# A change to a kernel

A Trainium2 kernel in raw Bass. Each change is traced through the code before it is run; then its result is given, and at the end why.

## The inputs

From the reference program:

~~~python
kernel_name = 'mk_xattn_ffn_d1_seqx_r8_4c5127'
~~~

The reference program's inputs, by name, type and shape:

~~~text
x: float32 [32, 64, 256]
ctx_2048: float32 [32, 64, 256]
L0_xattn_ln_w: float32 [256]
L0_xattn_ln_b: float32 [256]
L0_xattn_wq: float32 [2048, 256]
L0_xattn_wq_scale: float32 []
L0_xattn_q_in_scale: float32 [256]
L0_xattn_wqx: float32 [2048, 256]
L0_xattn_wqx_scale: float32 []
L0_xattn_qx_in_scale: float32 [256]
L0_xattn_wk: float32 [1024, 256]
L0_xattn_wk_scale: float32 []
L0_xattn_k_in_scale: float32 [256]
L0_xattn_wv: float32 [1024, 256]
L0_xattn_wv_scale: float32 []
L0_xattn_v_in_scale: float32 [256]
L0_xattn_w_kv_x: float32 [2048, 256]
L0_xattn_qln_w: float32 [128]
L0_xattn_qln_b: float32 [128]
L0_xattn_kln_w: float32 [128]
L0_xattn_kln_b: float32 [128]
L0_xattn_qxln_w: float32 [128]
L0_xattn_qxln_b: float32 [128]
L0_xattn_kxln_w: float32 [128]
L0_xattn_kxln_b: float32 [128]
L0_xattn_wproj: float32 [256, 4096]
L0_xattn_proj_w_scale: float32 []
L0_xattn_proj_in_scale: float32 []
L0_xattn_proj_smooth: float32 [4096]
L0_ffn_router_w: float32 [256, 8]
L0_ffn_w1: float32 [8, 256, 1024]
L0_ffn_w2: float32 [8, 512, 256]
L0_ffn_w_gate: float32 [256, 1024]
L0_ffn_w_up: float32 [256, 1024]
L0_ffn_w_down: float32 [1024, 256]
~~~

## The kernel

This version passes the check below. Parts that the changes do not touch are left out, as marked.

~~~python
from contextlib import ExitStack
import concourse.bass as bass
from concourse import mybir
F32 = mybir.dt.float32
F16 = mybir.dt.float16
BF16 = mybir.dt.bfloat16
U16 = mybir.dt.uint16
U32 = mybir.dt.uint32
I32 = mybir.dt.int32
ALU = mybir.AluOpType
ACT = mybir.ActivationFunctionType
AX = mybir.AxisListType
# ... lines 13 to 35 left out
E, F, SF = 8, 512, 1024
FK = F // P
ET = (2 * T + E * (P - 1)) // P
TURN = 4
# ... lines 40 to 43 left out
ROW = 2 * H + 4
# ... lines 45 to 56 left out
def build(nc, x, ctxT, cols, w_all, wprojT,
# ... lines 58 to 60 left out
    with ExitStack() as top:
# ... lines 62 to 73 left out
        xbuf = nc.dram_tensor("xbuf", [ET * P, ROW // 2], U32, kind="Internal").ap()
# ... lines 75 to 80 left out
        zero = sb("zero", [P, TURN - 1, ROW], F16)
        x_rows = xbuf.rearrange("(t p) d -> p t d", p=P)
        xbuf16 = xbuf.bitcast(F16)
        n3 = zero[:, 0, 0:2 * H].bitcast(F32)
        rowbuf = nc.dram_tensor("rowbuf", [P, NT, H], U32, kind="Internal").ap()
# ... lines 86 to 109 left out
        names = ("share_set aT_done aTh_done aTl_done wst_in1 wst_in0 w16_in0 "
# ... lines 111 to 115 left out
                 "mx_done sum_done rc_done clip_done pool_ve ve3 rs3 rw_in zero_set xbuf_zero "
# ... lines 117 to 131 left out
        with ExitStack() as ph:
# ... lines 133 to 185 left out
            w16 = [rows16(catq[:, n, :, :].rearrange("p a b -> p (a b)")) for n in range(2)]
            w16 += [rows16(flat(cat16[:, :, :]).bitcast(F16)), rows16(nst[:, 0:HC * H // 2].bitcast(F16))]
            w32 = [rows16(xhl[:, n // 2, n % 2, :].bitcast(F32)) for n in range(4)]
            v16 = [rows16(p[:, n, :, :].rearrange("p a b -> p (a b)").bitcast(F16))
                   for p in (prob, probT) for n in range(2)]
            cstage = wproj[:, :, :].rearrange("p a b -> p (a b)").bitcast(F32)
            CTX = ((0, 1), (1, 4), (4, 8), (8, 12), (12, NT))
            def ctx_part(ap, n):
                a, b = CTX[n]
                return ap[:, a:b, :, :].rearrange("p t k c -> p (t k c)")
            def ctx_source(n):
                a, b = CTX[n]
                return cstage[:, a * KT * P:b * KT * P]
            b_w = (b_o[0], b_o[1], b_acc)
            b_sum = b_pt
            ORDER = ((0, 1, 2, 3),) * 4
            PARTS = (JK, JQ, JV, JQX)
            PAIR = ((0, 0), (0, 1), (1, 0), (1, 1), (0, 2), (0, 3), (1, 2), (1, 3))
            SLOTS = PAIR + tuple((t, r) for t in range(2, NT) for r in range(4))
            UNITS = tuple((g, n) for g in (0, 1) for n in range(8)) \
                + tuple((g, n) for group in ((2, 3, 4, 5), (0, 1, 6, 7)) for g in (2, 3) for n in group)
            PREP = 7
            ROWS = -5
            SHARED_SLOT = 57
            def group_of(g, m):
                return 8 * (g // 2) + ((g % 2) if m == 0 else 6 + g % 2 if m == 3 else 1 + 2 * (g % 2) + m)
            def is_wide(g, m):
                return g >= 2 and m in (0, 3)
            def wide_index(g, m):
                return 2 * (g - 2) + m // 3
            def group_rows(g, m):
                return w_all[group_of(g, m), :, :].rearrange("d (h i) -> d h i", i=H)
            def unit_number(g, m, k):
                return UNITS.index((g, 2 * ORDER[g].index(m) + k))
            def place16(g, m):
                if g == 0:
                    return w16[m], "w16_in%d" % m, 16
                if g == 1:
                    return v16[m], "v16_in%d" % m, 16
                n = 2 * (g - 2) + m - 1
                return w16[n], "w16_in%d" % n, 32
            def scaled(t):
                return 4 * t if t < 2 else t + 6
            def scaled_halves(t):
                return 4 * t if t < 2 else 2 * t + 4
            def wide(ap, n):
                return ap.unsqueeze(2).to_broadcast([P, ap.shape[1], n])
            def row_slot(t, part):
                return SLOTS.index((t, 3)) + 2 + part + (1 if t == 0 and part == 2 else 0)
            def run_slots(eng, steps, between, behind):
                for N in range(-3, 4 * NT + 4):
                    if N in between:
                        between[N]()
                    for ahead, step, *label in steps:
                        if ahead == PREP:
                            if 8 <= N + ahead < 4 * NT:
                                step(eng, (N + ahead) // 4, (N + ahead) % 4)
                        elif ahead == ROWS:
                            for t in range(NT):
                                for part in range(3):
                                    if N == row_slot(t, part):
                                        step(eng, t, part)
                        elif 0 <= N + ahead < 4 * NT:
                            step(eng, N + ahead)
                        if label:
                            behind.get((N, label[0]), lambda: None)()
            def store_rows(sp, t):
                sp.wait_ge(s["xn_done"], t + 1)
                sp.dma_start_transpose(xhl[:, :, :, t * P:(t + 1) * P].rearrange("p a k t -> p (a k) t"), xr[:, :])\
                    .then_inc(s["xh_in"], 16)
                sp.dma_start(rowbuf[:, t, :], xr[:, :].bitcast(U32)).then_inc(s["row_out"], 16)
            def attention_sync(sp):
                sp.dma_start(col[:, :], cols).then_inc(s["cols_in"], 16)
                sp.dma_start(x_sb[:, 0:4, :], x_t[:, 0:4, :]).then_inc(s["x_in0"], 16)
                sp.wait_ge(s["v16_in1"], 16)
                sp.dma_start(cstage, ctxT).then_inc(s["ctx_in"], 16)
                for c in range(1, 4):
                    sp.dma_start(x_sb[:, 4 * c:4 * c + 4, :], x_t[:, 4 * c:4 * c + 4, :]).then_inc(s[f"x_in{c}"], 16)
                for g in (2, 3):
                    for m in (0, 3):
# ... lines 266 to 279 stand in the diff
                def step(pe, N):
                    i, r = SLOTS[N]
                    n, kind, u = 4 * N + c, r // 2, r % 2
                    after(pe, "raw_done", n - 1)
                    if c != 1:
                        after(pe, "sq_done", NN * N + max(c - 1, 0))
                    o = b_pj[c % 2][:, :]
                    at = (u, 2 + 2 * u, 3 + 2 * u, 6 + u)[c] * BANK
                    if kind == 1 and c in (0, 3):
                        terms = ((ctxh, w_hi), (ctxh, w_lo), (ctxl, w_hi))
                    else:
                        j = (JK, JQ, JQ, JV)[c] if kind == 0 else JQX
                        terms = ((j, w_hi), (j, w_lo))
                    if i < 2 and r == 0 and c in (0, 1, 3):
                        pe.wait_ge(s["xq_done"], 4 * i + (1, 2, 0, 3)[c])
                    if i < 2 and r == 2 and c == 1:
                        pe.wait_ge(s["xq_done"], 4 * i + 4)
                    if i >= 2 and r == 0 and c == 0:
                        pe.wait_ge(s["xq_done"], scaled(i) + 1)
                    if i == 0:
                        pe.wait_ge(s["wlo_done"], unit_number(r, c, KT - 1) + 1)
                    if i < 2 and r == 2 and c == 0:
                        pe.wait_ge(s["ctxl_done"], i + 1)
                    for k in range(KT):
                        for n_, (a, w) in enumerate(terms):
                            x = xq_all[:, ring(i), k, a, :] if isinstance(a, int) else a[:, bass.ds(i, 1), k, :].rearrange("p a t -> p (a t)")
                            last = pe.matmul(o, x, w[kind][:, k, at:at + BANK],
                                             start=(k == 0 and n_ == 0), stop=(k == KT - 1 and n_ == len(terms) - 1))
                    last.then_inc(s["proj_done"], 1)
                return step
            def pe_transpose(c):
                def step(pe, N):
                    m = NN * N + c
                    if c == 0:
                        pe.wait_ge(s["norm0_done"], N + 1)
                    else:
                        pe.wait_ge(s["norm_done"], 2 * N + c)
                    after(pe, "tev_done", m)
                    for hd in range(HC):
                        if c == 0:
                            o = b_tr[:, hd * P:(hd + 1) * P]
                        else:
                            o = b_tr[:, :].rearrange("p (g b h s) -> p g b h s", b=2, h=HPG,
                                                     s=S)[:, hd // HPG, :, hd % HPG, :]
                        last = pe.transpose(o, nrm[:, c, hd * P:(hd + 1) * P], ident[:, :])
                    last.then_inc(s["t_done"], 1)
                return step
            def pe_scores(pe, N):
                r = SLOTS[N][1]
                pe.wait_ge(s["tev_done"], NN * N + NN)
                after(pe, "sub_done", N)
                for g in range(GU):
                    for b in range(2):
                        for h in range(HPG):
                            rows = slice(h * S, (h + 1) * S)
                            last = pe.matmul(b_sc[rows, (g * 2 + b) * S:(g * 2 + b + 1) * S], qT[:, r % 2, g * 2 + b, rows],
                                             kT[:, r % 2, g, b * S:(b + 1) * S], start=True, stop=True)
                last.then_inc(s["sc_done"], 1)
            def pe_probT(pe, N):
                r = SLOTS[N][1]
                pe.wait_ge(s["pn_done"], N + 1)
                after(pe, "ptev_done", N)
                for t in range(2, NT):
                    if N == 4 * t - PREP:
                        pe.wait_ge(s["lnt_done"], KT * (t + 1))
                if N == 0:
                    pe.wait_ge(s["lnt_done"], KT * 2)
                if N == SHARED_SLOT + 1:
                    pe.wait_ge(s["wsc_step"], 1)
                for g in range(GU):
                    last = pe.transpose(b_pt[:, g * P:(g + 1) * P], flat(prob[:, r % 2, 2 * g:2 * g + 2, :]), ident[:, :])
                last.then_inc(s["pt_done"], 1)
            def pe_values(pe, N):
                r = SLOTS[N][1]
                if N == 0:
                    pe.wait_ge(s["wlo_done"], len(UNITS))
                pe.wait_ge(s["ptev_done"], N + 1)
                pe.wait_ge(s["raw_done"], 4 * N + 4)
                after(pe, "cev_done", N)
                for g in range(GU):
# ... lines 360 to 580 left out
            def dve_scale_chain(dve, n, at, sums):
# ... lines 582 to 584 left out
                dve.tensor_scalar(wshift[:, at].bitcast(U32), whalf[:, at].bitcast(U32), 1, None, ALU.logical_shift_right)\
                    .then_inc(s["wsc_step"], 1)
                dve.wait_ge(s["wsc_step"], 5 * n + 2)
                dve.tensor_scalar(wroot[:, at].bitcast(U32), wshift[:, at].bitcast(U32), EXPONENT, None, ALU.bitwise_and)\
# ... lines 589 to 640 left out
            def pool_rows(pool, t, part):
                if part:
                    return
                if isinstance(t, int) and t == 0:
                    pool.wait_ge(s["xbuf_zero"], 16 * -(-ET // (TURN - 1)))
# ... lines 646 to 801 left out
            def attention_vector(dve, tail):
# ... lines 803 to 821 left out
                dve.tensor_scalar(shift4[:, :].bitcast(U32), half4[:, :].bitcast(U32), 1, None, ALU.logical_shift_right)\
                    .then_inc(s["sstep"], 1)
                dve.wait_ge(s["sstep"], 2)
                dve.tensor_scalar(root4[:, :].bitcast(U32), shift4[:, :].bitcast(U32), EXPONENT, None, ALU.bitwise_and)\
# ... lines 826 to 865 left out
                def context_scale_end():
# ... lines 867 to 869 left out
                    dve.tensor_scalar(shift2[:, :].bitcast(U32), half2[:, :].bitcast(U32), 1, None, ALU.logical_shift_right)\
                        .then_inc(s["ctx_step"], 1)
                    dve.wait_ge(s["ctx_step"], 2)
                    dve.tensor_scalar(root2[:, :].bitcast(U32), shift2[:, :].bitcast(U32), EXPONENT, None, ALU.bitwise_and)\
# ... lines 874 to 970 left out
            def attention_gpsimd(pool):
# ... lines 972 to 1009 left out
                pool.memset(zero[:, :, :], 0.0).then_inc(s["zero_set"], 1)
                pool.wait_ge(s["zero_set"], 1)
                pool.iota(zero[:, :, 2 * H:2 * H + 2].bitcast(I32), pattern=[[P, TURN - 1], [0, 1]], base=T, channel_multiplier=1)\
                    .then_inc(s["zero_set"], 1)
# ... lines 1014 to 1017 left out
        pos = sb("pos", [P, 2, NT], U32, moe)
# ... lines 1019 to 1026 left out
        with ExitStack() as ph:
# ... lines 1028 to 1044 left out
            top8, idx8 = (w2h[:, E - 2, n * 2 * P:(n + 1) * 2 * P].bitcast(dt).rearrange("p (t e) -> p t e", e=E)
                          for n, dt in ((0, F32), (1, U32)))
# ... lines 1047 to 1076 left out
            gT = [w[:, :].bitcast(F16).rearrange("p (m r) -> p m r", r=TURN * P) for w in stage]
            def turned(t, m):
                return gT[t // TURN % len(gT)][:, m, t % TURN * P:(t % TURN + 1) * P]
# ... lines 1080 to 1100 left out
            def piece(n):
                at = stage[n % 3][:, :], s[f"wst_in{n % 3}"], 16 * (n // 3) + 16
                if n < 4:
                    j, half = n % 2, slice(n // 2 * SF // 2, (n // 2 + 1) * SF // 2)
                    src, *came = at
                    return (src.rearrange("p (k f) -> p k f", k=KT), *came), j, \
                        *(w[:, :].rearrange("p (k f) -> p k f", k=KT)[:, :, half] for w in sw[j])
# ... lines 1108 to 1129 left out
            def _(sp):
                attention_sync(sp)
                sp.wait_ge(s["proj_done"], 4 * (4 * NT - 2))
                for n in range(NPC):
# ... lines 1134 to 1139 left out
                    if n == 6:
# ... lines 1141 to 1143 left out
                        sp.dma_start(xn[:, :, 0:2 * H].bitcast(U32), rowbuf).then_inc(s["rows_in"], 16)
# ... lines 1145 to 1148 left out
                def turn_rows(q):
                    a, b = TURN * q, min(TURN * q + TURN, ET)
                    if q >= len(gT):
                        sp.wait_ge(s["eh_done"], TURN * (q - len(gT)) + TURN)
                    sp.dma_start_transpose(gT[q % len(gT)][:, :, 0:(b - a) * P], xbuf16[a * P:b * P, 0:2 * H])\
                        .then_inc(s[f"xg_in{q % 4}"], 16)
                def rows_meta(q):
                    a, b = TURN * q, min(TURN * q + TURN, ET)
                    if q >= NT // TURN:
                        sp.wait_ge(s["y_out"], 16 * (TURN * q - NT + TURN))
                    sp.dma_start(xn[:, a % NT:a % NT + b - a, 2 * H:ROW].bitcast(U32), x_rows[:, a:b, H:ROW // 2])\
# ... lines 1160 to 1162 left out
                for q in range(NT // TURN):
                    rows_meta(q)
                store_group(sp, NGT - 1)
                for t in range(LAST):
# ... lines 1167 to 1170 left out
                    if t % TURN == TURN - 1 and TURN * (t // TURN + len(gT)) < ET:
                        turn_rows(t // TURN + len(gT))
                    if t % TURN == TURN - 1 and t // TURN >= NT // TURN - 2 and TURN * (t // TURN + 2) < ET:
                        rows_meta(t // TURN + 2)
            @block.gpsimd
            def _(pool):
# ... lines 1177 to 1186 left out
                for slot in range(2):
# ... lines 1188 to 1190 left out
                    for t in range(NT):
                        pool.wait_ge(s["gu_done"], (NT * slot + t) // 2 + 14)
                        pool.indirect_dma_start(xbuf[:, :],
                                                bass.IndirectOffsetOnAxis(ap=pos[:, slot, t:t + 1], axis=0),
                                                xn[:, t, :].bitcast(U32), None).then_inc(s["scattered"], 16)
# ... lines 1196 to 1207 left out
                for t in range(ET):
                    if t % TURN == 0:
# ... lines 1210 to 1221 left out
            def _(pe):
                def first(t, e):
                    n = t % 2
                    if t % TURN == 0:
                        pe.wait_ge(s[f"xg_in{t // TURN % 4}"], 16 * (t // NT + 1))
# ... lines 1227 to 1462 left out
            def _(dve):
# ... lines 1464 to 1486 left out
                def indices(half):
                    for t in range(NT // 2 * half, NT // 2 * (half + 1)):
# ... lines 1489 to 1552 left out
                def landings():
# ... lines 1554 to 1558 left out
                    link(dve.scalar_tensor_tensor(estep[:, TURN - 1:ET:TURN], eidx[:, TURN - 1:ET:TURN], float(E),
                                                  estep[:, TURN - 1:ET:TURN], ALU.is_ge, ALU.max))
# ... lines 1561 to 1595 left out
                def low_x(t):
                    if t % TURN == 0:
                        dve.wait_ge(s[f"xm_in{t // TURN % 4}"], 16 * (t // NT + 1))
# ... lines 1599 to 1668 left out
def kernel(**inputs):
# ... lines 1670 to 1701 left out
    dense = [half for pair in zip(halves(w_gate), halves(w_up)) for half in pair]
# ... lines 1703 to 1708 left out
    out = nc.dram_tensor("out_0", (T + (TURN - 1) * P, H), F32, kind="ExternalOutput").ap()
# ... lines 1710 to 1712 left out
~~~

## The check

Each version is built for the chip and then run in the instruction-level simulator with its race detector on. The run must end, and the outputs must be finite and agree with the reference within bounds. A version can fail by a data race, a semaphore race, a deadlock, NaN or inf, wrong values, a read of memory that it has not written, or a refusal by the build. The simulator fills memory that was never written with NaN and refuses most reads of bytes that still belong to an earlier tile.

## Change 1, to the kernel above

~~~diff
--- before.py
+++ after.py
@@ -266,14 +266,16 @@
                         n = wide_index(g, m)
                         sp.dma_start(w32[n], group_rows(g, m)).then_inc(s[f"w32_in{n}"], 16)
                 sp.dma_start(rw[:, :, :], router.rearrange("(k p) e -> p k e", p=P)).then_inc(s["rw_in"], 16)
-                sp.wait_ge(s["zero_set"], 2)
-                for a in range(0, ET, TURN - 1):
-                    b = min(a + TURN - 1, ET)
-                    sp.dma_start(x_rows[:, a:b, :], zero[:, 0:b - a, :].bitcast(U32)).then_inc(s["xbuf_zero"], 16)
                 sp.wait_ge(s["wc_done"], 8 * 4)
                 for n in range(NPC):
                     after(sp, "wsq_done", n)
                     sp.dma_start(nst[:, :], ffw[n, :, :]).then_inc(s["nst_in"], 16)
+                    if n == 0:
+                        sp.wait_ge(s["zero_set"], 2)
+                    half = 7 * (TURN - 1)
+                    for a in range(n * half, min(n * half + half, ET), TURN - 1):
+                        b = min(a + TURN - 1, ET)
+                        sp.dma_start(x_rows[:, a:b, :], zero[:, 0:b - a, :].bitcast(U32)).then_inc(s["xbuf_zero"], 16)
                     if n % 2 and n > 2:
                         store_rows(sp, n // 2 - 1)
             def pe_project(c):
~~~

### Trace

1. The diff has one hunk, in `attention_sync` on the SP queue.
   - Removed: the wait `zero_set` >= 2 and the loop of zeroing DMAs from `zero` into `x_rows`, which stood between the `rw` load and the wait `wc_done` >= 32.
   - Added: inside `for n in range(NPC)`, after the `nst` load, the same wait at n == 0 and part of the same loop for each n, counted on `xbuf_zero`. New name: `half`. No shape, bank or buffer changes.

2. Are all chunks still issued? `CTX` ends in `(12, NT)` and `x_sb` is loaded for 16 tiles, so NT = 16 and T = 2048. ET = (4096 + 8*127)//128 = 5112//128 = 39. The step is TURN - 1 = 3.
   - Before: a = 0, 3, ..., 36, which is 13 DMAs.
   - n = 0: `range(0, min(21, 39), 3)` gives 0..18, 7 DMAs covering tiles 0 to 20.
   - n = 1: `range(21, min(42, 39), 3)` gives 21..36, 6 DMAs. The last has b = 39.
   - n = 2: `range(42, 39, 3)` is empty, and so is every later trip.
   The sum is 13, with no overlap and no gap. `if n == 6` in the later NPC loop shows that NPC exceeds 2.

3. Does the count meet its wait? Pool waits for `16 * -(-ET // (TURN - 1))` = 16*13 = 208. Seven DMAs give 112 and six more give 96, total 208. Only the full sum meets the wait, so 208 means that every DMA has landed, even though they share one semaphore and can complete out of order.

4. Is `zero` initialised before it is read? Pool does the memset (+1), waits for 1, then the iota (+1). SP waits for 2 at n == 0, before its first zeroing DMA. The n = 1 DMAs follow on the same queue, so the sequencer has already passed that wait. The `nst` load placed ahead of it does not touch `zero`.

5. Is `zero` overwritten while the later DMAs still read it? `n3` is `zero[:, 0, 0:2 * H]`, a scratch view of the same bytes. `pool_rows` at t == 0 waits for 208 before going on, which includes the n = 1 group. The use of `n3` itself is in left-out lines, but the guard keeps the same total meaning as before.

6. Can the scatter into `xbuf` overtake the zeroing? The `indirect_dma_start` calls into `xbuf` are issued by Pool in its own stream, after `attention_gpsimd` and so behind the 208 wait. `rows_meta` and `turn_rows` on SP come later still. DRAM order is therefore held by completion, not by queue position.

7. Can the new position close a cycle? Pool reaches the wait at `row_slot(0, 0)` = SLOTS.index((0, 3)) + 2 = 5 + 2 = 7. SP must by then pass `wc_done` >= 32 and, for the second group, `wsq_done` >= 1.
   - `UNITS` has 16 + 16 = 32 entries. `pe_values` at N == 0 already needs `wlo_done` >= 32, so weight preparation belongs before the slot 0 values and does not depend on Pool's slot 7 row work. The `wc_done` increments themselves are left out.
   - `wsq_done` >= 1 needs piece 0, whose `nst` load is now issued before any zeroing wait. Its load cannot hang on `xbuf_zero`.

8. At which slot is piece 0 squared? Those lines are left out. The printed pacing helps: at n = 2t + 3 SP runs `store_rows(t)`, waiting for `xn_done` >= t + 1, and part 2 of row t falls at slot 4t + 7 for t >= 2. That is two pieces per four slots. With about 30 pieces this places piece m near slot 2m, so piece 0 falls near the start, ahead of 7. The piece count is inferred, so a late first square on Pool or on an engine held by Pool remains the open risk.

9. Does `store_rows(0)` enter a cycle? It is at n = 3, after both zeroing groups have been issued. Row 0's part 2 is at slot 5 + 2 + 2 + 1 = 10, but it is SP's own order that counts: SP waits in `store_rows(0)` only after all 13 DMAs are issued, so Pool's 208 can be met. That closes it.

10. Is the wait on `zero_set` a new block for SP? Pool's two increments stand in the same place, and SP previously waited for them even before `wc_done`. The move relaxes this wait; nothing SP issues before it depends on the zeroing.

11. Legality: the DMA operands are textually the same, from SBUF to DRAM, with matching 32-bit dtypes. `half`, `a` and `b` are local to the function.

12. Weighing: counts, coverage and the guard on `zero` all hold. The riskiest access is the n = 1 read of `zero` against the later `n3` scratch, closed by Pool's wait for 208. The residual doubt is a deadlock through `wsq_done` >= 1 at Pool's slot 7, which the printed pacing makes unlikely. The forecast is a pass.

Verdict before the run: it passes the check (chance of passing: 79 in 100).

### Result

The version passed the check. It also gave the right result on a Trainium2 chip.

## Why change 1 passed

A near version deadlocked:

~~~text
DeadlockException: Deadlock detected!
simulate(): machine quiescent with 9 timeline(s) still parked — deadlock:
  Core 0: PL waits for SP, SP waits for DVE, DVE waits for ACT, ACT waits for PL.
  Core 0: PL is stuck at I-614 (EventSemaphore, just before kernel.py:649): xbuf_zero (Sem180) is 64 and must be >= 208. SP I-82 (DMACopy, kernel.py:277) would add 16, but comes 3 instructions after I-78, where SP is stuck; 8 more instructions would add to it.
  Core 0: SP is stuck at I-78 (DmaTransposeAnt, kernel.py:254): xn_done (Sem192) is 0 and must be >= 1. DVE I-16276 (TensorScalarPtr, kernel.py:543) would add 1, but DVE is stuck at it; 15 more instructions would add to it.
[cut]
~~~

From that version to this one:

~~~diff
--- before.py
+++ after.py
@@ -273,6 +273,7 @@
                     if n == 0:
                         sp.wait_ge(s["zero_set"], 2)
-                    a, b = n * (TURN - 1), min((n + 1) * (TURN - 1), ET)
-                    if a < ET:
+                    half = 7 * (TURN - 1)
+                    for a in range(n * half, min(n * half + half, ET), TURN - 1):
+                        b = min(a + TURN - 1, ET)
                         sp.dma_start(x_rows[:, a:b, :], zero[:, 0:b - a, :].bitcast(U32)).then_inc(s["xbuf_zero"], 16)
                     if n % 2 and n > 2:
~~~

The risk is a cycle through row 0. Pool's `pool_rows` at t == 0 waits for `xbuf_zero` >= 16*13 = 208. SP's `store_rows(sp, 0)`, called at n == 3, waits for `xn_done` >= 1. The zeroing DMAs share SP's in-order stream, so all 13 must be issued before that wait.

`for a in range(n * half, min(n * half + half, ET), TURN - 1)` with `half` = 21 issues 7 at n == 0 and 6 at n == 1, so all 13 stand ahead of n == 3.

The near version issued one per trip from `a, b = n * (TURN - 1), ...`. By `store_rows(0)` it had issued those of n = 0 to 3, 4*16 = 64, the value in the message. The other 9 (I-82 and "8 more instructions") stood behind I-78. SP waited for DVE's `xn_done`, DVE for ACT, ACT for Pool, and Pool for 208. The rule comes from the code's own order and the message: an increment behind a wait on one queue cannot help to meet that wait.

At n == 1 SP still waits through `after(sp, "wsq_done", n)`. The near run shows that this is met without Pool's rows: SP got past the `wsq_done` waits of n = 1 to 3, and Pool never got past its wait for 208.

The trace in hindsight. The forecast was right. Step 9 decided it: `store_rows(0)` "is at n = 3, after both zeroing groups have been issued". Steps 2 and 3 supply its counts, 7 + 6 = 13 and 208, which recount correctly, as do slots 7 and 10. Step 8 rests on a guess at the piece count and pacing, and step 7 on left-out `wc_done` increments and on the unprinted helper `after`. The near run settles both: with Pool stuck before 208, SP had already reached I-78. Steps 5 and 6 lean on left-out uses of `n3` and left-out Pool lines. The simulator pass found no race there, and the chip run gave the right result.

To carry over. When DMAs that feed one counted wait are spread over a loop on an in-order queue, find the first wait in that loop that depends on what the engine does behind the counted wait, and count that every increment is issued before it.
